# A change to a kernel

A Trainium2 kernel in raw Bass. Each change is traced through the code before it is run; then its result is given, and at the end why.

## The inputs

From the reference program:

~~~python
kernel_name = 'mk_prb_d1_jaxref_r8_d39e0a'
_drawn_inputs = setup_inputs
def setup_inputs(seed: int=0):
    np.random.seed(seed)
    _w = jnp.asarray
    def _L0_attn_setup():
        import jax, jax.numpy as jnp
        import numpy as np
        NUM_BUCKETS = 63
        def _rp_bucket(N):
            rel = jnp.arange(N)[None, :] - jnp.arange(N)[:, None]
            half = NUM_BUCKETS // 2
            return (jnp.clip(rel, -half, half) + half).astype(jnp.int32)
        key = jax.random.key(seed)
        ks = jax.random.split(key, 7)
        B, N, C, H = (4, 128, 128, 16)
        hd = C // H
        g = lambda k, shp, sc: jax.random.normal(k, shp, jnp.float32) * sc
        return {'x': g(ks[0], (B, N, C), 1.0), 'w_qkv': g(ks[1], (3 * C, C), C ** (-0.5)), 'w_proj': g(ks[2], (C, C), C ** (-0.5)), 'b_proj': jnp.zeros((C,), jnp.float32), 'rpe_q_table': g(ks[3], (H, hd, NUM_BUCKETS), 0.02), 'rpe_k_table': g(ks[4], (H, hd, NUM_BUCKETS), 0.02), 'rpe_v_table': g(ks[5], (H, NUM_BUCKETS, hd), 0.02)}
    _L0_attn_in = _L0_attn_setup()
    def _L0_ffn_setup():
        import jax, jax.numpy as jnp
        import numpy as np
        E = 64
        K = 6
        CAP = 64
        ROUTE_SCALE = 1.0
        key = jax.random.key(seed)
        ks = jax.random.split(key, 9)
        B, S, D, I = (2, 128, 128, 88)
        SI = 2 * I
        s = 0.02
        return {'x': jax.random.normal(ks[0], (B, S, D), jnp.float32), 'gate_w': jax.random.normal(ks[1], (E, D), jnp.float32) * s, 'gate_b': jnp.zeros((E,), jnp.float32), 'w1': jax.random.normal(ks[2], (E, I, D), jnp.float32) * s, 'w2': jax.random.normal(ks[3], (E, D, I), jnp.float32) * s, 'w3': jax.random.normal(ks[4], (E, I, D), jnp.float32) * s, 'ws1': jax.random.normal(ks[5], (SI, D), jnp.float32) * s, 'ws2': jax.random.normal(ks[6], (D, SI), jnp.float32) * s, 'ws3': jax.random.normal(ks[7], (SI, D), jnp.float32) * s}
    _L0_ffn_in = _L0_ffn_setup()
    _d = {'L0_attn_x': _L0_attn_in['x'], 'L0_attn_w_qkv': _L0_attn_in['w_qkv'], 'L0_attn_w_proj': _L0_attn_in['w_proj'], 'L0_attn_b_proj': _L0_attn_in['b_proj'], 'L0_attn_rpe_q_table': _L0_attn_in['rpe_q_table'], 'L0_attn_rpe_k_table': _L0_attn_in['rpe_k_table'], 'L0_attn_rpe_v_table': _L0_attn_in['rpe_v_table'], 'L0_ffn_gate_w': _L0_ffn_in['gate_w'], 'L0_ffn_gate_b': _L0_ffn_in['gate_b'], 'L0_ffn_w1': _L0_ffn_in['w1'], 'L0_ffn_w2': _L0_ffn_in['w2'], 'L0_ffn_w3': _L0_ffn_in['w3'], 'L0_ffn_ws1': _L0_ffn_in['ws1'], 'L0_ffn_ws2': _L0_ffn_in['ws2'], 'L0_ffn_ws3': _L0_ffn_in['ws3']}
    _x0 = _d['L0_attn_x']
    _d['L0_attn_x'] = jax.random.normal(jax.random.fold_in(jax.random.key(seed), 1), (4, 1024, 128), dtype=_x0.dtype)
    del _x0
    return _d
def setup_inputs(seed=0):
    import zlib
    import numpy as np
    out = dict(_drawn_inputs(seed))
    spreads = {'L0_attn_b_proj': (0.0, 0.367), 'L0_ffn_gate_b': (0.0, 0.8)}
    factors = {'L0_attn_rpe_q_table': 39.96,
     'L0_attn_rpe_k_table': 64.0,
     'L0_attn_rpe_v_table': 16.493,
     'L0_ffn_gate_w': 8.0,
     'L0_ffn_w1': 8.0,
     'L0_ffn_w2': 8.0,
     'L0_ffn_w3': 8.0,
     'L0_ffn_ws1': 8.0,
     'L0_ffn_ws2': 8.0,
     'L0_ffn_ws3': 8.0}
    for name, (base, spread) in spreads.items():
        noise = np.random.default_rng([zlib.crc32(name.encode()), seed]).standard_normal(out[name].shape)
        drawn = base * np.exp(spread * noise) if base else spread * noise
        out[name] = jnp.asarray(drawn.astype(out[name].dtype))
    for name, factor in factors.items():
        out[name] = (out[name] * factor).astype(out[name].dtype)
    return out
~~~

## The kernel

This version passes the check below. Parts that the changes do not touch are left out, as marked.

~~~python
from contextlib import ExitStack
import concourse.bass as bass
from concourse import mybir
F32 = mybir.dt.float32
BF16 = mybir.dt.bfloat16
I32 = mybir.dt.int32
ALU = mybir.AluOpType
ACT = mybir.ActivationFunctionType
AX = mybir.AxisListType
P = 128
COMBOS = 6
K_PART = [0, 0, 1, 1, 0, 2]
Q_PART = [0, 1, 0, 1, 2, 0]
TILE = 32
WIN = 3 * TILE
DIST = 4 * TILE - 1
ROW_M = 64
ROW_C = 67
ROW_K = 73
ROWS = 76
DROW = 1024 + 128
# ... lines 22 to 24 left out
def wait(eng, sem, value):
    if not isinstance(value, int) or value > 0:
        eng.wait_ge(sem, value)
# ... lines 28 to 33 left out
def value_kind(variant, s):
    if variant == 0:
        return 0
    if variant == 1:
# ... lines 38 to 45 stand in the diff
    G = T // 512
    H = 16
    HD = C // H
    HEADS = B * H
    NJ = N // P
    E = gate_b.shape[1]
    I = w1.shape[2]
    SC = float(HD) ** -0.5
    TOPK, CAP = 6, 64
# ... lines 55 to 57 left out
    with ctx:
        def sb(name, shape, dt=F32):
            return ctx.enter_context(nc.sbuf_tensor(name, shape, dt))
        def sem(name):
            return ctx.enter_context(nc.semaphore(name))
        def dram(name, shape, dt=F32):
            return nc.dram_tensor(name, shape, dt, kind="Internal").ap()
        q_stack = dram("q_stack", [H * HD, COMBOS, T], BF16)
# ... lines 66 to 72 stand in the diff
        dp_d = dram("dp_d", [DIST, DROW])
        xb_d = dram("xb_d", [E * CAP, C])
        yb_d = dram("yb_d", [E * CAP, C])
# ... lines 76 to 82 stand in the diff
        Qs = sb("Qs", [ROWS, 4, N], BF16)
        Ks = sb("Ks", [ROWS, 4, 2, N], BF16)
        Ksf = Ks[:, :, :, :].rearrange("p a b c -> p (a b c)")
        Qsf = Qs[:, :, :].rearrange("p a b -> p (a b)")
        tab = sb("tab", [ROWS, 4, 2, P], BF16)
        WT = sb("WT", [P, 4, NJ, WIN])
        Vst = sb("Vst", [P, 2, NJ, 8, 9])
        dq_e = sb("dq_e", [P, N])
        dq_s = sb("dq_s", [P, N])
        aj_e = sb("aj_e", [P, NJ, P])
        pa_s = sb("pa_s", [P, NJ, P])
        dp_e = sb("dp_e", [P, N])
        dp_s = sb("dp_s", [P, N])
# ... lines 96 to 99 left out
        ident = sb("ident", [P, P])
        zcol = sb("zcol", [P, 1])
# ... lines 102 to 104 left out
        yg = sb("yg", [P, TOPK, C])
# ... lines 106 to 108 left out
        ew2 = sb("ew2", [P, 2, 2 * C])
        exb = sb("exb", [P, 2, C])
        def cut(t, at, shape, dt=F32):
            n = 1
            for s in shape[1:]:
                n *= s
            w = n if dt == F32 else n // 2
            a = t[:, at:at + w]
            if dt != F32:
                a = a.bitcast(dt)
            names = " ".join("abcd"[:len(shape) - 1])
            kw = {"abcd"[k]: shape[k + 1] for k in range(len(shape) - 1)}
            return (a.rearrange(f"p ({names}) -> p {names}", **kw) if len(shape) > 2 else a), at + w
        at = 0
        LG, at = cut(PT, at, [P, NB, E])
        RB, at = cut(PT, at, [P, NB, E])
        RC, at = cut(PT, at, [P, NB, E])
        RD, at = cut(PT, at, [P, NB, E])
        ONf = ON[:, :, :].rearrange("p a b -> p (a b)")
        at = 0
        RV66, at = cut(ONf, at, [P, NB, E + 2])
        maskb, at = cut(ONf, at, [P, NB, E], BF16)
# ... lines 131 to 153 stand in the diff
        at = 0
        HG, at = cut(WTf, at, [P, 2, 512])
        wq_s, at = cut(WTf, at, [P, 3 * C + E])
        ws1_s, at = cut(WTf, at, [P, 2 * I])
        ws3_s, at = cut(WTf, at, [P, 2 * I])
        ws2_s, at = cut(WTf, at, [P, 2, C])
        bp_s, at = cut(WTf, at, [P, C])
        cqk, at = cut(WTf, at, [P, 2, 2 * H])
        st6, at = cut(WTf, at, [P, NB, 6])
        mean, at = cut(WTf, at, [P, NB])
# ... lines 164 to 189 stand in the diff
        xt_psum, xt_ready, qk_psum, qf_ready, kf_ready = (
            sem("xt_psum"), sem("xt_ready"), sem("qk_psum"), sem("qf_ready"), sem("kf_ready"))
        vg_psum, vg_copied = sem("vg_psum"), sem("vg_copied")
        sh_psum, sh_exp, sh_ready, z_psum, z_added = (
            sem("sh_psum"), sem("sh_exp"), sem("sh_ready"), sem("z_psum"), sem("z_added"))
        c_psum, cf_ready, cqk_scaled = sem("c_psum"), sem("cf_ready"), sem("cqk_scaled")
        q_cut, k_cut, c_cut, stacks_out = sem("q_cut"), sem("k_cut"), sem("c_cut"), sem("stacks_out")
        tv_psum, tv_ready, tabs_cut, tabs_out = (
            sem("tv_psum"), sem("tv_ready"), sem("tabs_cut"), sem("tabs_out"))
        route_max, route_exp, mask_ready, pos_psum, pos_read, idx_ready, wts_ready = (
            sem("route_max"), sem("route_exp"), sem("mask_ready"), sem("pos_psum"), sem("pos_read"),
            sem("idx_ready"), sem("wts_ready"))
        stack_in = [sem(f"stack_in{r}") for r in range(4)]
        wt_in = [sem(f"wt_in{r}") for r in range(4)]
# ... lines 204 to 207 left out
        dq_psum, dq_copied, dq_out, dq_in = sem("dq_psum"), sem("dq_copied"), sem("dq_out"), sem("dq_in")
        aj_psum, aj_copied, aj_out = sem("aj_psum"), sem("aj_copied"), sem("aj_out")
# ... lines 210 to 223 left out
        def iterations(eng, body):
# ... lines 225 to 230 left out
            with eng.Fori(HALF_LOOPS, LOOPS) as i:
                for r in range(4):
# ... lines 233 to 250 stand in the diff
            sp.dma_start(bp_s, b_proj.partition_broadcast(P)).then_inc(w_in, 16)
            sp.dma_start(gb_s, gate_b.partition_broadcast(P)).then_inc(w_in, 16)
# ... lines 253 to 264 stand in the diff
            sp.dma_start(dp_d[:, N:DROW], Z[0:DIST, 0:P]).then_inc(zeros_out, 16)
            sp.dma_start(pa_d.rearrange("(a p) n -> p a n", p=P), Z[:, :].rearrange("p (a n) -> p a n", n=P)).then_inc(zeros_out, 16)
            for n in range(E * CAP // 1024):
                sp.dma_start(xb_d[n * 1024:(n + 1) * 1024, :].rearrange("(p a) n -> p (a n)", p=P),
                             Z[:, :]).then_inc(zeros_out, 16)
            Zb = Z[0:H, :].bitcast(BF16)
# ... lines 271 to 298 stand in the diff
            def load_stacks(i, c):
                h, r = (4 * i + c) % HEADS, c % 4
                b, hh = batch_of(h), h % H
                tok = bass.ds(b * N, N)
                qs = q_stack.rearrange("(h d) n t -> h (d n) t", h=H)[bass.ds(hh, 1), :, tok].rearrange("a n t -> (a n) t")
                sp.dma_start(Qs[0:48, r, :], qs).then_inc(stack_in[r], 16)
                sp.dma_start(Qs[ROW_M:ROW_M + 9, r, :], q_far[bass.ds(hh, 1), :, tok].rearrange("a n t -> (a n) t")
                             ).then_inc(stack_in[r], 16)
                ks = k_stack.rearrange("(h d) n t -> h (d n) t", h=H)[bass.ds(hh, 1), :, tok].rearrange("a n t -> (a n) t")
                kf = k_far[bass.ds(hh, 1), :, tok].rearrange("a (v n) t -> n (a v) t", v=2)
                for v in range(2):
# ... lines 310 to 316 stand in the diff
            def window_out(c, i, part):
                h = 4 * i + c
                sp.wait_ge(s2_read, SLOTS * h + 8 * part + 8)
                wait(sp, pa_in, 16 * h)
                for s in range(4):
                    src = rows(PT[:, :], 0, PT[TILE * s:TILE * s + TILE, 0:1].ap)
                    base = PT[TILE * s:TILE * s + TILE, TILE * s + 4 * part * (N + P):TILE * s + 4 * part * (N + P) + WIN]
                    src = rows(base, base.offset, [list(base.ap[0]), [N + P, 4], [1, WIN]])
                    sp.dma_start(shear(s, 4 * part, 4 * part + 4, pa_d), src).then_inc(pa_out[part], 16)
            def iteration(i, c, peeled):
                h = 4 * i + c
                on = lambda n: (not peeled) or 0 <= c + n < HEADS
                if on(-1):
                    window_out(c - 1, i, 1)
                if on(3):
                    wait(sp, s2_ready, SLOTS * h)
                    load_stacks(i, c + 3)
                if on(-1):
                    sp.wait_ge(pa_out[0], 64 * h)
                    sp.wait_ge(pa_out[1], 64 * h)
                    wait(sp, dp_psum, h - 1)
                    sp.dma_start(pa_s[:, :, :], pa_d.rearrange("(a p) n -> p a n", p=P)).then_inc(pa_in, 16)
                if on(2):
                    sp.wait_ge(dq_copied, h + 3)
                    wait(sp, dq_in, 16 * (h + 2))
                    sp.dma_start(dq_d[:, 64:64 + N], dq_e[0:DIST, :]).then_inc(dq_out, 16)
                    sp.wait_ge(dq_out, 16 * (h + 3))
                    wait(sp, aj_psum, h + 2)
                    sp.dma_start(dq_s[0:DIST, :], rows(dq_d, 1, [[DROW + 1, DIST], [1, N]])).then_inc(dq_in, 16)
                    sp.wait_ge(aj_copied, h + 3)
                    if not peeled or c + 1 >= 0:
                        sp.wait_ge(wt_in[(c + 1) % 4], 64 * (i + (c + 1) // 4 + 1))
                    sp.dma_start(aj_d.rearrange("(a p) n -> p a n", p=P), aj_e[:, :, :]).then_inc(aj_out, 16)
                    sp.wait_ge(aj_out, 16 * (h + 3))
                    wait(sp, s2_ready, SLOTS * (h - 1))
# ... lines 352 to 390 left out
            with sp.Fori(0, G) as g:
                sp.wait_ge(pj_add, g + 1)
                sp.dma_start(ov[:, bass.ds(g * 4, 4), :], X[:, bass.ds(g * 4, 4), :]).then_inc(stored, 16)
# ... lines 394 to 461 stand in the diff
                for k in range(TOPK):
# ... lines 463 to 485 left out
        @block.tensor
# ... lines 487 to 529 stand in the diff
                mm(PS[:, m, :], trib, maskb[:, 8 * m:8 * m + 8, :].rearrange("p a e -> p (a e)"), stop=False)
# ... lines 531 to 700 left out
        @block.scalar
# ... lines 702 to 725 stand in the diff
            act.wait_ge(wts_ready, 1)
            act.wait_ge(pads_set, 1)
# ... lines 728 to 775 left out
        def _(dve):
            n = [0]
            def step(ins):
# ... lines 779 to 785 stand in the diff
            for a in range(2):
                ins = dve.tensor_copy(TV[:, :, 4 * a:4 * a + 4, :].rearrange("p h v d -> p v h d"),
                                      PS[:, a, :].rearrange("p (v h d) -> p v h d", v=4, h=H))
            ins.then_inc(tv_ready, 1)
            dve.wait_ge(x_in, 64)
            with dve.Fori(0, NB) as k:
                dve.bn_stats(st6[:, bass.ds(k, 1), :].rearrange("p a s -> p (a s)"),
                             X[:, bass.ds(k, 1), :].rearrange("p a c -> p (a c)")).then_inc(bn_done, 1)
            dve.wait_ge(bn_done, NB)
            step(dve.tensor_copy(tmpn[:, 0, :], st6[:, :, 1]))
            step(dve.tensor_tensor(mean, tmpn[:, 0, :], st6[:, :, 4], ALU.add))
            step(dve.tensor_tensor(tmpn[:, 0, :], tmpn[:, 0, :], st6[:, :, 4], ALU.subtract))
            step(dve.tensor_tensor(tmpn[:, 1, :], tmpn[:, 0, :], tmpn[:, 0, :], ALU.mult))
# ... lines 799 to 803 left out
            dve.sem_inc(stats_ready, 1)
# ... lines 805 to 834 stand in the diff
                    src = PS[:, 3 + a, 0:384].rearrange("p (q n) -> p q n", q=2)
                    for q in range(2):
                        dve.tensor_copy(
                            VRf[:, bass.ds(g // 2, 1), bass.ds((g % 2) * 4 + 2 * a + q, 1), :, :].rearrange("p b j h d -> p (b j h) d"),
# ... lines 839 to 857 stand in the diff
            dve.wait_ge(vg_copied, G)
# ... lines 859 to 907 left out
            def iteration(i, c, peeled):
                h = 4 * i + c
                on = lambda m: (not peeled) or 0 <= c + m < HEADS
                for s in range(SLOTS):
# ... lines 912 to 933 left out
                    if s == 4 and on(0):
# ... lines 935 to 937 left out
                        dve.tensor_tensor(Vst[:, c % 2, :, :, 0:HD], v.unsqueeze(2).broadcast_to([P, NJ, 8, HD]),
                                          t.unsqueeze(1).broadcast_to([P, NJ, 8, HD]), ALU.add).then_inc(v_ready, 1)
                    if s == 6 and on(-2):
                        hh = h - 2
                        dve.wait_ge(fin_psum, h - 1)
# ... lines 943 to 949 stand in the diff
                    if s == 9 and on(2):
                        dve.wait_ge(aj_psum, h + 3)
                        wait(dve, aj_out, 16 * (h + 2))
# ... lines 953 to 988 left out
def kernel(**inputs):
# ... lines 990 to 993 left out
    H, HD, NBK = a["attn_rpe_q_table"].shape
    C = H * HD
    E, D = a["ffn_gate_w"].shape
    I = a["ffn_w1"].shape[1]
# ... lines 998 to 1006 stand in the diff
            t[h, :, 0, h] = table[h, :, lower]
# ... lines 1008 to 1017 stand in the diff
            k = value_kind(v, s)
# ... lines 1019 to 1025 left out
    arrays = {
        "x": a["attn_x"],
        "wqkvg": np.concatenate([wqkv.T, a["ffn_gate_w"].T], axis=1),
        "w_proj": a["attn_w_proj"].T,
# ... lines 1030 to 1037 stand in the diff
        "w1": a["ffn_w1"].transpose(2, 0, 1),
        "w3": a["ffn_w3"].transpose(2, 0, 1),
        "w2": a["ffn_w2"].transpose(2, 0, 1),
        "ws1": a["ffn_ws1"].T,
        "ws3": a["ffn_ws3"].T,
# ... lines 1043 to 1049 stand in the diff
    }
    nc = bacc.Bacc("TRN2", target_bir_lowering=False, num_devices=1)
    args, feed = [], {}
    for name, v in arrays.items():
        v = np.ascontiguousarray(v)
        feed[f"in_{name}"] = v
        args.append(nc.dram_tensor(f"in_{name}", v.shape, mybir.dt.from_np(v.dtype), kind="ExternalInput").ap())
# ... lines 1057 to 1060 left out
~~~

## The check

Each version is built for the chip and then run in the instruction-level simulator with its race detector on. The run must end, and the outputs must be finite and agree with the reference within bounds. A version can fail by a data race, a semaphore race, a deadlock, NaN or inf, wrong values, a read of memory that it has not written, or a refusal by the build. The simulator fills memory that was never written with NaN and refuses most reads of bytes that still belong to an earlier tile.

## Change 1, to the kernel above

~~~diff
--- before.py
+++ after.py
@@ -38,8 +38,8 @@
         return 1
     r = {2: -1, 3: 4}.get(variant, variant - 4)
     return None if abs(s - r) <= 1 else (0 if s < r else 1)
-def program(nc, x, wqkvg, w_proj, b_proj, rk_far, rq_far, rk_rows, rq_rows, rv_rows, rv_far,
-            gate_b, w1, w3, w2, ws1, ws3, ws2, ident_c, tri_c, part_c, kconst_c, vmask_c, slot_c, out):
+def program(nc, x, wqkvg, w_proj, b_proj, rk_far, rq_far, rk_dist, rq_dist, rv_rows, rv_far,
+            gate_b, w1, w3, w2, ws1, ws3, ws2, ident_c, tri_c, kconst_c, vmask_c, slot_c, out):
     B, N, C = x.shape
     T = B * N
     NB = T // P
@@ -66,7 +66,7 @@
         k_stack = dram("k_stack", [H * HD, COMBOS, T], BF16)
         q_far = dram("q_far", [H, 9, T], BF16)
         k_far = dram("k_far", [H, 6, T], BF16)
-        tab_stack = dram("tab_stack", [48, H, 2, P], BF16)
+        tab_stack = dram("tab_stack", [H * HD, COMBOS, 2, P], BF16)
         dq_d = dram("dq_d", [DIST, DROW])
         aj_d = dram("aj_d", [N, P])
         pa_d = dram("pa_d", [N, P])
@@ -76,7 +76,7 @@
         X = sb("X", [P, NB, C])
         XNA = sb("XNA", [P, NB, C])
         VR = sb("VR", [P, B, H, NJ, HD])
-        ON = sb("ON", [P, NB, C])
+        ON = sb("ON", [P, max(NB, 32), C])
         TV = sb("TV", [P, H, 8, HD])
         PT = sb("PT", [P, TILE + NJ * N + TILE])
         accm = sb("accm", [P, 2, N])
@@ -131,23 +131,24 @@
         assert at <= NB * C
         accf = accm[:, :, :].rearrange("p a b -> p (a b)")
         prevb, at = cut(accf, 0, [P, NB, E], BF16)
-        at = 0
-        XN, at = cut(accf, at, [P, 4, C])
-        XT, at = cut(accf, at, [P, 512])
+        pas = pa_s[:, :, :].rearrange("p a b -> p (a b)")
+        XN, at = cut(accf, 0, [P, 4, C])
+        XT, at = cut(accf, at, [P, 2, 512])
         QF, at = cut(accf, at, [P, 512])
-        KF, at = cut(accf, at, [P, 512])
-        at = 0
-        CF, at = cut(dq_e, at, [P, 512])
-        QR, at = cut(dq_e, at, [P, 512])
-        at = 0
-        KR, at = cut(dp_e, at, [P, 512])
-        CR, at = cut(dp_e, at, [P, 512])
-        at = 0
-        QP, at = cut(dq_s, at, [P, 3, 512], BF16)
-        at = 0
-        KP, at = cut(dp_s, at, [P, 3, 512], BF16)
-        pas = pa_s[:, :, :].rearrange("p a b -> p (a b)")
-        CP, at = cut(pas, 0, [P, 3, 512], BF16)
+        CF, QR = dq_e[:, 0:512], dq_e[:, 512:N]
+        KR, CR = dp_e[:, 0:512], dp_e[:, 512:N]
+        QP = [cut(dq_s, 0, [P, 3, 512], BF16)[0]]
+        KP = [cut(dp_s, 0, [P, 3, 512], BF16)[0]]
+        CP = [cut(pas, 0, [P, 3, 512], BF16)[0]]
+        fz = 0
+        QP1, fz = cut(ONf, fz, [P, 3, 512], BF16)
+        KP1, fz = cut(ONf, fz, [P, 3, 512], BF16)
+        CP1, fz = cut(ONf, fz, [P, 3, 512], BF16)
+        QP.append(QP1)
+        KP.append(KP1)
+        CP.append(CP1)
+        KF, fz = cut(ONf, fz, [P, 512])
+        Z, fz = cut(ONf, fz, [P, 1024])
         aje = aj_e[:, :, :].rearrange("p a b -> p (a b)")
         EX, at = cut(aje, 0, [P, 2, 512])
         WTf = WT[:, :, :, :].rearrange("p a b c -> p (a b c)")
@@ -164,26 +165,28 @@
         rstd, at = cut(WTf, at, [P, NB])
         tmpn, at = cut(WTf, at, [P, 2, NB])
         assert at <= 3072
-        Vf = Vst[:, :, :, :, :].rearrange("p a b c d -> p (a b c d)")
+        ygf = yg[:, :, :].rearrange("p a b -> p (a b)")
         at = 0
-        gb_s, at = cut(Vf, at, [P, E])
-        slot_s, at = cut(Vf, at, [P, E])
-        trib, at = cut(Vf, at, [P, P], BF16)
-        oneb, at = cut(Vf, at, [P, P], BF16)
-        rmax, at = cut(Vf, at, [P, NB])
-        rsum, at = cut(Vf, at, [P, NB])
-        top8, at = cut(Vf, at, [P, NB, 8])
-        assert at <= 1152
+        gb_s, at = cut(ygf, at, [P, E])
+        slot_s, at = cut(ygf, at, [P, E])
+        trib, at = cut(ygf, at, [P, P], BF16)
+        oneb, at = cut(ygf, at, [P, P], BF16)
+        rmax, at = cut(ygf, at, [P, NB])
+        rsum, at = cut(ygf, at, [P, NB])
+        top8, at = cut(ygf, at, [P, NB, 8])
+        assert at <= TOPK * C
         vm_s = dp_s[0:2, 0:8 * P]
         ewf = ew[:, :, :].rearrange("p a b -> p (a b)")
         rvf_s = ewf[0:2, 0:C]
-        part_s = sb("part_s", [48, 2, 3])
+        tres = exb
+        tprt, _ = cut(ew2[:, :, :].rearrange("p a b -> p (a b)"), 0, [P, 3, 2, P], BF16)
         PS = ctx.enter_context(nc.psum_tensor("PS", [P, 8, 512], F32))
         MISC = PS[:, 6:8, :].rearrange("p a b -> p (a b)")
         w_in, x_in, c_in, tabs_in = sem("w_in"), sem("x_in"), sem("c_in"), sem("tabs_in")
-        zero_set, one_set, zeros_out = sem("zero_set"), sem("one_set"), sem("zeros_out")
+        zero_set, one_set, zeros_out, zcol_set, k_zeroed = (
+            sem("zero_set"), sem("one_set"), sem("zeros_out"), sem("zcol_set"), sem("k_zeroed"))
         psum_zeroed, pads_set, kconst_in = sem("psum_zeroed"), sem("pads_set"), sem("kconst_in")
-        dve_step, pool_step, cut_step = sem("dve_step"), sem("pool_step"), sem("cut_step")
+        dve_step, cut_step, tab_step = sem("dve_step"), sem("cut_step"), sem("tab_step")
         bn_done, max_step, rden_ready = sem("bn_done"), sem("max_step"), sem("rden_ready")
         stats_ready, rstd_ready = sem("stats_ready"), sem("rstd_ready")
         xn_ready, xna_copied = sem("xn_ready"), sem("xna_copied")
@@ -233,18 +236,41 @@
                     body(i, 2 + r, False)
             for h in range(HEADS - 2, HEADS + 2):
                 body(0, h, True)
+        def groups(eng, body):
+            body(0, 0)
+            if G > 2:
+                with eng.Fori(0, (G - 2) // 2) as k:
+                    body(2 * k + 1, 1)
+                    body(2 * k + 2, 0)
+            body(G - 1, 1)
+        def after(g, n=1):
+            return not isinstance(g, int) or g + n < G
         def batch_of(h):
             b = h // H
             return b if isinstance(h, int) else nc.s_assert_within(
                 b, 0, B - 1, skip_runtime_bounds_check_because="the loops' heads are below HEADS")
         def rows(t, offset, pattern):
             return bass.AP(t.tensor, offset, pattern)
+        STORES = 16 * (3 + 3 + 4)
         ZEROS = 16 * (5 + E * CAP // 1024 + 3 * (T // 1024))
         block = ctx.enter_context(nc.Block())
         @block.sync
         def _(sp):
+            def parts_out(dst, src, part, sem_):
+                for n in range(0, COMBOS, 2):
+                    a, b = part[n], part[n + 1]
+                    s = src[:, a:a + 1, :].ap
+                    view = bass.AP(src.tensor, src[:, a:a + 1, :].offset,
+                                   [list(s[0]), [(b - a) * src.ap[1][0], 2], list(s[-1])])
+                    sp.dma_start(dst[:, n:n + 2, :], view).then_inc(sem_, 16)
+            xv = x.rearrange("b (j p) c -> p (b j) c", p=P)
+            for g in range(4):
+                n = NB // 4
+                sp.dma_start(X[:, n * g:n * g + n, :], xv[:, n * g:n * g + n, :]).then_inc(x_in, 16)
+            for dst, src in ((tres[:, 0, :], rk_dist), (tres[:, 1, :], rq_dist), (ident[:, :], ident_c)):
+                sp.dma_start(dst, src).then_inc(tabs_in, 16)
             for dst, src in ((wq_s, wqkvg), (ws1_s, ws1), (ws3_s, ws3), (wp[:, :], w_proj),
-                             (ident[:, :], ident_c), (cqk[:, 0, :], rk_far), (cqk[:, 1, :], rq_far)):
+                             (cqk[:, 0, :], rk_far), (cqk[:, 1, :], rq_far)):
                 sp.dma_start(dst, src).then_inc(w_in, 16)
             sp.dma_start(ws2_s[0:I], ws2.rearrange("c i d -> i c d")).then_inc(w_in, 16)
             sp.dma_start(RV[0:DIST, :, :], rv_rows).then_inc(w_in, 16)
@@ -253,12 +279,10 @@
             sp.dma_start(slot_s, slot_c.partition_broadcast(P)).then_inc(w_in, 16)
             sp.dma_start(vm_s, vmask_c).then_inc(w_in, 16)
             sp.dma_start(rvf_s, rv_far).then_inc(w_in, 16)
-            xv = x.rearrange("b (j p) c -> p (b j) c", p=P)
-            for g in range(4):
-                n = NB // 4
-                sp.dma_start(X[:, n * g:n * g + n, :], xv[:, n * g:n * g + n, :]).then_inc(x_in, 16)
+            sp.wait_ge(tabs_cut, 1)
+            parts_out(tab_stack[:, :, 0, :], tprt[:, :, 0, :], K_PART, tabs_out)
+            parts_out(tab_stack[:, :, 1, :], tprt[:, :, 1, :], Q_PART, tabs_out)
             sp.wait_ge(zero_set, 1)
-            Z = dp_e
             sp.dma_start(dq_d[:, 0:N], Z[0:DIST, :]).then_inc(zeros_out, 16)
             sp.dma_start(dq_d[:, N:DROW], Z[0:DIST, 0:P]).then_inc(zeros_out, 16)
             sp.dma_start(dp_d[:, 0:N], Z[0:DIST, :]).then_inc(zeros_out, 16)
@@ -271,28 +295,20 @@
             for n in range(3):
                 for m in range(T // 1024):
                     sp.dma_start(q_far[:, n, m * 1024:(m + 1) * 1024], Zb[:, 0:1024]).then_inc(zeros_out, 16)
-            sp.wait_ge(zeros_out, ZEROS)
-            with sp.Fori(0, G) as g:
+            def stores(g, p):
                 tok = bass.ds(g * 512, 512)
                 sp.wait_ge(q_cut, g + 1)
-                for n, part in enumerate(Q_PART):
-                    sp.dma_start(q_stack[:, n, tok], QP[:, part, :]).then_inc(stacks_out, 16)
+                parts_out(q_stack[:, :, tok], QP[p], Q_PART, stacks_out)
                 sp.wait_ge(k_cut, g + 1)
-                for n, part in enumerate(K_PART):
-                    sp.dma_start(k_stack[:, n, tok], KP[:, part, :]).then_inc(stacks_out, 16)
+                parts_out(k_stack[:, :, tok], KP[p], K_PART, stacks_out)
                 sp.wait_ge(c_cut, g + 1)
-                for n in range(3):
-                    for m in range(2):
-                        sp.dma_start(q_far[:, 3 + 3 * m + n, tok],
-                                     CP[16 * m:16 * m + 16, n, :]).then_inc(stacks_out, 16)
-                        sp.dma_start(k_far[:, 3 * m + n, tok],
-                                     CP[32 + 16 * m:48 + 16 * m, n, :]).then_inc(stacks_out, 16)
-            sp.wait_ge(stacks_out, 24 * 16 * G)
-            sp.wait_ge(tabs_cut, 2)
-            for n, t in ((0, Ksf), (1, Qsf)):
-                sp.dma_start(tab_stack[:, :, n, :],
-                             t[0:48, 0:H * P].rearrange("p (h n) -> p h n", h=H)).then_inc(tabs_out, 16)
-            sp.wait_ge(tabs_out, 32)
+                for m in range(2):
+                    sp.dma_start(q_far[:, 3 + 3 * m:6 + 3 * m, tok], CP[p][16 * m:16 * m + 16, :, :]).then_inc(stacks_out, 16)
+                    sp.dma_start(k_far[:, 3 * m:3 * m + 3, tok], CP[p][32 + 16 * m:48 + 16 * m, :, :]).then_inc(stacks_out, 16)
+            groups(sp, stores)
+            sp.wait_ge(zeros_out, ZEROS)
+            sp.wait_ge(stacks_out, STORES * G)
+            sp.wait_ge(tabs_out, 96)
             sp.wait_ge(pads_set, 1)
             sp.wait_ge(kconst_in, 64)
             sp.wait_ge(wts_ready, 1)
@@ -310,7 +326,8 @@
                     sp.dma_start(Ks[0:48, r, v, :], ks).then_inc(stack_in[r], 16)
                 sp.dma_start(Ks[ROW_K:ROWS, r, :, :], kf).then_inc(stack_in[r], 16)
                 sp.dma_start(tab[0:48, r, :, :],
-                             tab_stack[:, bass.ds(hh, 1), :, :].rearrange("p a v n -> p (a v) n")).then_inc(stack_in[r], 16)
+                             tab_stack.rearrange("(h d) n v p -> h (d n) v p", h=H)[bass.ds(hh, 1), :, :, :].rearrange(
+                                 "a n v p -> (a n) v p")).then_inc(stack_in[r], 16)
             def shear(s, J0, J1, t):
                 return rows(t, (P * J0 + TILE * s) * P + TILE - 1,
                             [[P - 1, TILE], [P * P, J1 - J0], [1, WIN]])
@@ -394,68 +411,38 @@
             sp.wait_ge(stored, 16 * G)
         @block.gpsimd
         def _(pool):
-            n = [0]
-            def step(ins):
-                n[0] += 1
-                ins.then_inc(pool_step, 1)
-                pool.wait_ge(pool_step, n[0])
-            pool.memset(dp_e[:, :], 0.0).then_inc(zero_set, 1)
+            pool.memset(Z, 0.0).then_inc(zero_set, 1)
             pool.dma_start(trib, tri_c).then_inc(c_in, 16)
-            pool.dma_start(part_s[:, :, :], part_c).then_inc(c_in, 16)
             pool.memset(oneb, 1.0).then_inc(one_set, 1)
-            pool.wait_ge(c_in, 32)
-            pool.wait_ge(zeros_out, ZEROS)
-            zero_row = zcol[:, :].broadcast_to([P, 512])
-            step(pool.memset(zcol[:, :], 0.0))
-            with pool.Fori(0, G) as g:
-                pool.wait_ge(xn_ready, g + 1)
-                pool.tensor_copy(XNA[:, bass.ds(g * 4, 4), :], XN).then_inc(xna_copied, 1)
-                for m, (F, R, Pt, rdy, done, np_) in enumerate(
-                        ((KF, KR, KP, kf_ready, k_cut, P), (CF, CR, CP, cf_ready, c_cut, 64))):
-                    def gstep(ins, k):
-                        ins.then_inc(cut_step, 1)
-                        pool.wait_ge(cut_step, g * 8 + (4 * m + k))
-                    pool.wait_ge(rdy, g + 1)
-                    pool.wait_ge(stacks_out, 24 * 16 * g)
-                    gstep(pool.tensor_tensor(Pt[0:np_, 0, :], F[0:np_, :], zero_row[0:np_, :], ALU.add), 1)
-                    gstep(pool.tensor_tensor(R[0:np_, :], F[0:np_, :], Pt[0:np_, 0, :], ALU.subtract), 2)
-                    gstep(pool.tensor_tensor(Pt[0:np_, 1, :], R[0:np_, :], zero_row[0:np_, :], ALU.add), 3)
-                    gstep(pool.tensor_tensor(R[0:np_, :], R[0:np_, :], Pt[0:np_, 1, :], ALU.subtract), 4)
-                    pool.tensor_tensor(Pt[0:np_, 2, :], R[0:np_, :], zero_row[0:np_, :], ALU.add).then_inc(done, 1)
-            res = Ksf[0:48, 4 * N:8 * N].bitcast(F32)
-            prt = Ksf[0:48, 2 * N:4 * N]
-            mul = Qsf[0:48, 2 * N:4 * N]
-            for m, (src, dst) in enumerate(((rk_rows, Ksf), (rq_rows, Qsf))):
-                part = dst[0:48, 0:H * P]
-                pool.dma_start(res, src).then_inc(tabs_in, 16)
-                pool.wait_ge(tabs_in, 16 * (m + 1))
-                if m == 1:
-                    step(pool.tensor_scalar(res, res, SC, None, ALU.mult))
-                step(pool.tensor_copy(prt, res))
-                step(pool.tensor_tensor(res, res, prt, ALU.subtract))
-                step(pool.tensor_scalar(part, prt, part_s[:, m, 0:1], None, ALU.mult))
-                for k in (1, 2):
-                    step(pool.tensor_copy(prt, res))
-                    if k == 1:
-                        step(pool.tensor_tensor(res, res, prt, ALU.subtract))
-                    step(pool.tensor_scalar(mul, prt, part_s[:, m, k:k + 1], None, ALU.mult))
-                    ins = pool.tensor_tensor(part, part, mul, ALU.add)
-                    if k == 1:
-                        step(ins)
-                ins.then_inc(tabs_cut, 1)
-                pool.wait_ge(tabs_cut, m + 1)
-            pool.wait_ge(tabs_out, 32)
-            pool.wait_ge(wts_ready, 1)
+            pool.memset(Ks[:, :, :, :], 0.0).then_inc(k_zeroed, 1)
+            pool.wait_ge(k_zeroed, 1)
+            for r in range(4):
+                pool.dma_start(Ks[ROW_M:ROW_K, r, :, :], kconst_c).then_inc(kconst_in, 16)
             pool.memset(Qs[:, :, :], 1.0)
             pool.memset(tab[:, :, :, :], 0.0)
             for J in range(2):
                 pool.memset(Vst[:, J, :, :, :], 1.0)
+            pool.memset(zcol[:, :], 0.0).then_inc(zcol_set, 1)
+            pool.wait_ge(zcol_set, 1)
+            zero_row = zcol[:, :].broadcast_to([P, 512])
+            pool.wait_ge(c_in, 16)
+            def group(g, p):
+                pool.wait_ge(xn_ready, g + 1)
+                pool.tensor_copy(XNA[:, bass.ds(g * 4, 4), :], XN).then_inc(xna_copied, 1)
+                for m, (F, R, Pt, rdy, done, np_) in enumerate(
+                        ((KF, KR, KP[p], kf_ready, k_cut, P), (CF, CR, CP[p], cf_ready, c_cut, 64))):
+                    def gstep(ins, k):
+                        ins.then_inc(cut_step, 1)
+                        pool.wait_ge(cut_step, g * 6 + (3 * m + k))
+                    pool.wait_ge(rdy, g + 1)
+                    gstep(pool.tensor_tensor(R[0:np_, :], F[0:np_, :], Pt[0:np_, 0, :], ALU.subtract), 1)
+                    gstep(pool.tensor_tensor(Pt[0:np_, 1, :], R[0:np_, :], zero_row[0:np_, :], ALU.add), 2)
+                    gstep(pool.tensor_tensor(R[0:np_, :], R[0:np_, :], Pt[0:np_, 1, :], ALU.subtract), 3)
+                    pool.tensor_tensor(Pt[0:np_, 2, :], R[0:np_, :], zero_row[0:np_, :], ALU.add).then_inc(done, 1)
+            groups(pool, group)
+            pool.wait_ge(wts_ready, 1)
             pool.memset(PT[:, 0:TILE], 0.0)
-            pool.memset(PT[:, TILE + NJ * N:], 0.0)
-            pool.memset(Ks[:, :, :, :], 0.0).then_inc(pads_set, 1)
-            pool.wait_ge(pads_set, 1)
-            for r in range(4):
-                pool.dma_start(Ks[ROW_M:ROW_K, r, :, :], kconst_c).then_inc(kconst_in, 16)
+            pool.memset(PT[:, TILE + NJ * N:], 0.0).then_inc(pads_set, 1)
             pool.wait_ge(idx_ready, 1)
             pool.wait_ge(xna_copied, G)
             for blk in range(NB):
@@ -487,43 +474,53 @@
         def _(pe):
             def mm(o, l, r, start=True, stop=True):
                 return pe.matmul(o, l, r, start=start, stop=stop, skip_group_check=True)
-            pe.wait_ge(w_in, 16 * 14)
+            pe.wait_ge(w_in, 16 * 13)
+            pe.wait_ge(tabs_in, 48)
             for v in range(8):
                 ins = mm(PS[:, v // 4, (v % 4) * P:(v % 4 + 1) * P], vm_s[:, v * P:(v + 1) * P], rvf_s,
                          start=v % 4 == 0)
             ins.then_inc(tv_psum, 1)
             pe.wait_ge(tv_ready, 1)
             pe.wait_ge(cqk_scaled, 1)
-            with pe.Fori(0, G) as g:
+            def transposes(g):
                 pe.wait_ge(xn_ready, g + 1)
-                pe.wait_ge(z_added, g)
+                wait(pe, z_added, g - 1)
                 for q in range(4):
                     ins = pe.transpose(PS[:, 0, q * P:(q + 1) * P], XN[:, q, :], ident[:, :])
                 ins.then_inc(xt_psum, 1)
-                pe.wait_ge(xt_ready, g + 1)
-                pe.wait_ge(cf_ready, g)
-                mm(PS[:, 1, :], wq_s[:, 0:C], XT).then_inc(qk_psum, 1)
-                pe.wait_ge(sh_ready, 2 * g)
-                mm(PS[:, 2, :], wq_s[:, C:2 * C], XT).then_inc(qk_psum, 1)
-                pe.wait_ge(vg_copied, g)
-                for q in range(4):
-                    ins = mm(PS[:, 3 + q // 2, (q % 2) * 192:(q % 2) * 192 + 192], XT[:, q * P:(q + 1) * P],
-                             wq_s[:, 2 * C:3 * C + E], start=q % 2 == 0)
-                ins.then_inc(vg_psum, 1)
-                mm(PS[0:I, 5, :], ws1_s[:, 0:I], XT)
-                mm(PS[0:I, 6, :], ws3_s[:, 0:I], XT).then_inc(sh_psum, 1)
-                mm(PS[0:I, 7, :], ws1_s[:, I:2 * I], XT)
-                pe.wait_ge(kf_ready, g + 1)
-                mm(PS[0:I, 2, :], ws3_s[:, I:2 * I], XT).then_inc(sh_psum, 1)
-                pe.wait_ge(qf_ready, g + 1)
-                mm(PS[0:32, 1, :], cqk[:, 0, :], QF)
-                mm(PS[32:64, 1, :], cqk[:, 1, :], KF).then_inc(c_psum, 1)
+            def shared_out(g):
                 pe.wait_ge(sh_ready, 2 * g + 2)
                 for q in range(4):
                     for a in range(2):
                         ins = mm(PS[:, 0, q * P:(q + 1) * P], HG[0:I, a, q * P:(q + 1) * P], ws2_s[0:I, a, :],
                                  start=q == 0 and a == 0, stop=a == 1)
                 ins.then_inc(z_psum, 1)
+            def group(g, p):
+                XTp = XT[:, p, :]
+                pe.wait_ge(xt_ready, g + 1)
+                wait(pe, cf_ready, g)
+                mm(PS[:, 1, :], wq_s[:, 0:C], XTp).then_inc(qk_psum, 1)
+                wait(pe, vg_copied, g)
+                for q in range(4):
+                    ins = mm(PS[:, 3 + q // 2, (q % 2) * 192:(q % 2) * 192 + 192], XT[:, p, q * P:(q + 1) * P],
+                             wq_s[:, 2 * C:3 * C + E], start=q % 2 == 0)
+                ins.then_inc(vg_psum, 1)
+                if not isinstance(g, int) or g > 0:
+                    shared_out(g - 1)
+                mm(PS[:, 2, :], wq_s[:, C:2 * C], XTp).then_inc(qk_psum, 1)
+                mm(PS[0:I, 5, :], ws1_s[:, 0:I], XTp)
+                mm(PS[0:I, 6, :], ws3_s[:, 0:I], XTp).then_inc(sh_psum, 1)
+                mm(PS[0:I, 7, :], ws1_s[:, I:2 * I], XTp)
+                pe.wait_ge(kf_ready, g + 1)
+                mm(PS[0:I, 2, :], ws3_s[:, I:2 * I], XTp).then_inc(sh_psum, 1)
+                if after(g):
+                    transposes(g + 1)
+                pe.wait_ge(qf_ready, g + 1)
+                mm(PS[0:32, 1, :], cqk[:, 0, :], QF)
+                mm(PS[32:64, 1, :], cqk[:, 1, :], KF).then_inc(c_psum, 1)
+            transposes(0)
+            groups(pe, group)
+            shared_out(G - 1)
             pe.wait_ge(mask_ready, 1)
             pe.wait_ge(z_added, G)
             for m in range(NB // 8):
@@ -702,24 +699,33 @@
         def _(act):
             act.wait_ge(stats_ready, 1)
             act.activation(rstd, rstd, ACT.Sqrt).then_inc(rstd_ready, 1)
-            with act.Fori(0, G) as g:
+            def columns(g, p):
                 act.wait_ge(xt_psum, g + 1)
-                act.wait_ge(sh_psum, 2 * g)
-                act.activation(XT, PS[:, 0, :], ACT.Copy).then_inc(xt_ready, 1)
+                wait(act, sh_psum, 2 * g - 2)
+                act.activation(XT[:, p, :], PS[:, 0, :], ACT.Copy).then_inc(xt_ready, 1)
+            def group(g, p):
                 act.wait_ge(qk_psum, 2 * g + 1)
-                act.wait_ge(q_cut, g)
-                act.wait_ge(c_psum, g)
-                act.activation(QF, PS[:, 1, :], ACT.Copy, scale=SC).then_inc(qf_ready, 1)
+                wait(act, stacks_out, STORES * (g - 1))
+                wait(act, q_cut, g)
+                wait(act, c_psum, g)
+                act.activation(QF, PS[:, 1, :], ACT.Copy, scale=SC)
+                act.activation(QP[p][:, 0, :], PS[:, 1, :], ACT.Copy, scale=SC).then_inc(qf_ready, 1)
                 act.wait_ge(qk_psum, 2 * g + 2)
-                act.wait_ge(k_cut, g)
-                act.activation(KF, PS[:, 2, :], ACT.Copy).then_inc(kf_ready, 1)
-                act.wait_ge(sh_ready, 2 * g)
+                wait(act, k_cut, g)
+                act.activation(KF, PS[:, 2, :], ACT.Copy)
+                act.activation(KP[p][:, 0, :], PS[:, 2, :], ACT.Copy).then_inc(kf_ready, 1)
+                wait(act, sh_ready, 2 * g)
                 for a in range(2):
                     act.wait_ge(sh_psum, 2 * g + a + 1)
                     act.activation(EX[0:I, a, :], PS[0:I, 5 + 2 * a, :], ACT.Exp, scale=-1.0).then_inc(sh_exp, 1)
+                if after(g):
+                    columns(g + 1, 1 - p)
                 act.wait_ge(c_psum, g + 1)
-                act.wait_ge(c_cut, g)
-                act.activation(CF[0:64, :], PS[0:64, 1, :], ACT.Copy).then_inc(cf_ready, 1)
+                wait(act, c_cut, g)
+                act.activation(CF[0:64, :], PS[0:64, 1, :], ACT.Copy)
+                act.activation(CP[p][0:64, 0, :], PS[0:64, 1, :], ACT.Copy).then_inc(cf_ready, 1)
+            columns(0, 0)
+            groups(act, group)
             act.wait_ge(route_max, 1)
             act.activation(RB[:, :, :].rearrange("p a e -> p (a e)"), RB[:, :, :].rearrange("p a e -> p (a e)"),
                            ACT.Exp).then_inc(route_exp, 1)
@@ -779,7 +785,13 @@
                 n[0] += 1
                 ins.then_inc(dve_step, 1)
                 dve.wait_ge(dve_step, n[0])
-            dve.wait_ge(w_in, 16 * 14)
+            dve.wait_ge(tabs_in, 48)
+            step(dve.tensor_scalar(tres[:, 1, :], tres[:, 1, :], SC, None, ALU.mult))
+            for k in range(2):
+                step(dve.tensor_copy(tprt[:, k, :, :], tres[:, :, :]))
+                step(dve.tensor_tensor(tres[:, :, :], tres[:, :, :], tprt[:, k, :, :], ALU.subtract))
+            dve.tensor_copy(tprt[:, 2, :, :], tres[:, :, :]).then_inc(tabs_cut, 1)
+            dve.wait_ge(w_in, 16 * 13)
             dve.tensor_copy(identb[:, :], ident[:, :])
             dve.tensor_scalar(cqk[:, 1, :], cqk[:, 1, :], SC, None, ALU.mult).then_inc(cqk_scaled, 1)
             dve.wait_ge(tv_psum, 1)
@@ -805,30 +817,35 @@
             dve.wait_ge(rstd_ready, 1)
             step(dve.reciprocal(rstd, rstd))
             base = n[0]
-            PER = 10
-            with dve.Fori(0, G) as g:
+            def rows_of(g):
+                wait(dve, xt_psum, g)
+                wait(dve, xna_copied, g)
+                for q in range(4):
+                    ins = dve.tensor_scalar(XN[:, q, :], X[:, bass.ds(g * 4 + q, 1), :].rearrange("p a c -> p (a c)"),
+                                            mean[:, bass.ds(g * 4 + q, 1)], rstd[:, bass.ds(g * 4 + q, 1)],
+                                            ALU.subtract, ALU.mult)
+                ins.then_inc(xn_ready, 1)
+            def shared_add(g):
+                dve.wait_ge(z_psum, g + 1)
+                dve.tensor_tensor(X[:, bass.ds(g * 4, 4), :], X[:, bass.ds(g * 4, 4), :],
+                                  PS[:, 0, :].rearrange("p (q c) -> p q c", q=4), ALU.add).then_inc(z_added, 1)
+            PER = 9
+            def group(g, p):
                 k = [0]
                 def gstep(ins):
                     k[0] += 1
                     ins.then_inc(dve_step, 1)
                     dve.wait_ge(dve_step, g * PER + (base + k[0]))
-                dve.wait_ge(xt_psum, g)
-                dve.wait_ge(xna_copied, g)
-                for q in range(4):
-                    ins = dve.tensor_scalar(XN[:, q, :], X[:, bass.ds(g * 4 + q, 1), :].rearrange("p a c -> p (a c)"),
-                                            mean[:, bass.ds(g * 4 + q, 1)], rstd[:, bass.ds(g * 4 + q, 1)],
-                                            ALU.subtract, ALU.mult)
-                ins.then_inc(xn_ready, 1)
+                if after(g):
+                    rows_of(g + 1)
                 dve.wait_ge(xn_ready, g + 1)
                 dve.tensor_tensor(X[:, bass.ds(g * 4, 4), :], X[:, bass.ds(g * 4, 4), :],
                                   bp_s[:, :].unsqueeze(1).broadcast_to([P, 4, C]), ALU.add)
                 dve.wait_ge(qf_ready, g + 1)
-                dve.wait_ge(stacks_out, 24 * 16 * g)
-                gstep(dve.tensor_copy(QP[:, 0, :], QF))
-                gstep(dve.tensor_tensor(QR, QF, QP[:, 0, :], ALU.subtract))
-                gstep(dve.tensor_copy(QP[:, 1, :], QR))
-                gstep(dve.tensor_tensor(QR, QR, QP[:, 1, :], ALU.subtract))
-                dve.tensor_copy(QP[:, 2, :], QR).then_inc(q_cut, 1)
+                gstep(dve.tensor_tensor(QR, QF, QP[p][:, 0, :], ALU.subtract))
+                gstep(dve.tensor_copy(QP[p][:, 1, :], QR))
+                gstep(dve.tensor_tensor(QR, QR, QP[p][:, 1, :], ALU.subtract))
+                dve.tensor_copy(QP[p][:, 2, :], QR).then_inc(q_cut, 1)
                 dve.wait_ge(vg_psum, g + 1)
                 VRf = VR[:, :, :, :, :].rearrange("p b h j d -> p b j h d")
                 for a in range(2):
@@ -839,19 +856,21 @@
                             src[:, q, 0:C].rearrange("p (h d) -> p h d", h=H))
                     ins = dve.tensor_copy(LG[:, bass.ds(g * 4 + 2 * a, 2), :], src[:, :, C:C + E])
                 ins.then_inc(vg_copied, 1)
+                if not isinstance(g, int) or g > 0:
+                    shared_add(g - 1)
                 for a in range(2):
                     dve.wait_ge(sh_exp, 2 * g + a + 1)
                     gstep(dve.tensor_scalar(EX[0:I, a, :], EX[0:I, a, :], 1.0, None, ALU.add))
                     gstep(dve.reciprocal(EX[0:I, a, :], EX[0:I, a, :]))
-                    if a == 0:
-                        dve.wait_ge(z_psum, g)
                     gstep(dve.tensor_tensor(EX[0:I, a, :], PS[0:I, 5 + 2 * a, :], EX[0:I, a, :], ALU.mult))
                     dve.tensor_tensor(HG[0:I, a, :], PS[0:I, 6 if a == 0 else 2, :], EX[0:I, a, :], ALU.mult).then_inc(sh_ready, 1)
-                dve.wait_ge(z_psum, g + 1)
-                dve.tensor_tensor(X[:, bass.ds(g * 4, 4), :], X[:, bass.ds(g * 4, 4), :],
-                                  PS[:, 0, :].rearrange("p (q c) -> p q c", q=4), ALU.add).then_inc(z_added, 1)
-            assert k[0] == PER
+                assert k[0] == PER
+            rows_of(0)
+            groups(dve, group)
+            shared_add(G - 1)
             n[0] = base + PER * G
+            dve.wait_ge(zeros_out, ZEROS)
+            dve.wait_ge(stacks_out, STORES * G)
             def over_e(a):
                 return a.unsqueeze(2).broadcast_to([P, NB, E])
             dve.wait_ge(z_added, G)
@@ -943,7 +962,7 @@
                         o = MISC[:, 0:128].rearrange("p (a b) -> p a b", a=NJ)
                         dve.reciprocal(rden[:, :], o[:, :, HD]).then_inc(rden_ready, 1)
                         dve.wait_ge(rden_ready, h - 1)
-                        dst = ON[:, :, :].rearrange("p (b j) (h d) -> p b h j d", b=B, h=H)[
+                        dst = ON[:, 0:NB, :].rearrange("p (b j) (h d) -> p b h j d", b=B, h=H)[
                             :, bass.ds(batch_of(hh), 1), bass.ds(hh % H, 1), :, :].rearrange("p b h j d -> p (b h j) d")
                         dve.tensor_tensor(dst, o[:, :, 0:HD], rden[:, :].unsqueeze(2).broadcast_to([P, NJ, HD]),
                                           ALU.mult).then_inc(on_ready, 1)
@@ -998,9 +1017,8 @@
     f32 = np.float32
     def by_distance(table, sign):
         return table[..., np.clip(sign * (np.arange(P) - (DIST // 2)), -31, 31) + 31]
-    def stack_rows(table, sign):
-        t = by_distance(table, sign).transpose(1, 0, 2)
-        return np.repeat(t, COMBOS, axis=0).reshape(COMBOS * HD, H * P)
+    def rows_by_distance(table, sign):
+        return by_distance(table, sign).reshape(C, P)
     def far(table, lower, upper):
         t = np.zeros((H, HD, 2, H), f32)
         for h in range(H):
@@ -1008,10 +1026,6 @@
             t[h, :, 1, h] = table[h, :, upper]
         return t.reshape(C, 2 * H)
     wqkv = a["attn_w_qkv"]
-    part = np.zeros((COMBOS * HD, 2, 3), f32)
-    for r in range(COMBOS * HD):
-        part[r, 0, K_PART[r % COMBOS]] = 1
-        part[r, 1, Q_PART[r % COMBOS]] = 1
     vmask = np.zeros((2, 8, P), f32)
     for v in range(8):
         for s in range(4):
@@ -1030,8 +1044,8 @@
         "b_proj": a["attn_b_proj"].reshape(1, C),
         "rk_far": far(a["attn_rpe_k_table"], 0, NBK - 1),
         "rq_far": far(a["attn_rpe_q_table"], NBK - 1, 0),
-        "rk_rows": stack_rows(a["attn_rpe_k_table"], -1),
-        "rq_rows": stack_rows(a["attn_rpe_q_table"], 1),
+        "rk_dist": rows_by_distance(a["attn_rpe_k_table"], -1),
+        "rq_dist": rows_by_distance(a["attn_rpe_q_table"], 1),
         "rv_rows": by_distance(a["attn_rpe_v_table"].transpose(0, 2, 1), -1).transpose(2, 0, 1)[:DIST],
         "rv_far": np.stack([a["attn_rpe_v_table"][:, 0].reshape(C), a["attn_rpe_v_table"][:, NBK - 1].reshape(C)]),
         "gate_b": a["ffn_gate_b"].reshape(1, E),
@@ -1043,7 +1057,6 @@
         "ws2": a["ffn_ws2"].T.reshape(2, I, D),
         "ident_c": np.eye(P, dtype=f32),
         "tri_c": np.triu(np.ones((P, P), f32), 1),
-        "part_c": part,
         "kconst_c": kc,
         "vmask_c": vmask.reshape(2, 8 * P),
         "slot_c": (np.arange(E) * 64 + 1).astype(f32).reshape(1, E),
~~~

### Trace

1. The hunks in order.
- Signature and arguments: `rk_dist`, `rq_dist` replace the row tables; `part_c` goes.
- `tab_stack` becomes [128, 6, 2, 128]; `ON` gets `max(NB, 32)` blocks.
- Aliases: `XT` has two slots. `QP`, `KP`, `CP` are lists of two, with second slots, `KF` and `Z` in `ONf`. Routing constants move from `Vst` to `yg`; `tres` is `exb`, `tprt` is in `ew2`.
- Semaphores: `zcol_set`, `k_zeroed`, `tab_step` are new; `pool_step` goes.
- Helpers: `groups`, `after`, `STORES`.
- SP: load order, merged stores through `parts_out`, `tab_stack` view.
- Pool: early memsets, three cut steps per operand.
- PE: transposes of g+1 moved up, shared output deferred by one group.
- ACT: writes part 0 itself and waits `stacks_out`.
- DVE: table split, `rows_of`, `shared_add`, PER = 9.
- Host: tables; the `ON[:, 0:NB, :]` view is in DVE's `iteration`.

2. Sizes. T = 4096, NB = 32, G = 8. `ONf` has 4096 words: three slots of 768 give 2304, `KF` reaches 2816, `Z` 3840. It fits. `accf` has 2048: XN 512, XT 1024, QF 512, exactly full. `tprt` needs 384 of `ew2`'s 512 words. `ON` does not grow.

3. Do the counts agree? `w_in`: six in the loop, then ws2, RV, bp, gb, slot, vm, rvf make 13, as waited. `tabs_in` is 3 × 16 = 48. `tabs_out` is six DMAs, 96. `STORES` is 3 + 3 + 4 DMAs, 160. DVE steps per group: three for Q and three for each of two `a`, so 9. Pool's are 6.

4. Does `groups` cover each g with the right parity? body(0,0); k = 0..2 gives (1,1),(2,0) up to (5,1),(6,0); then (7,1). Each g once, p = g mod 2.

5. `parts_out` views. K_PART pairs (0,0), (1,1), (0,2) give steps 0, 0, 2 parts; Q_PART pairs (0,1), (0,1), (2,0) give +1, +1, −2 with the offset at part 2. The steps stay within a partition's row, in dim 1, and only the source repeats, which the DMA page permits. `tab_stack` rows read as h, (d n), matching `Qs[0:48]`. The host's `reshape(C, P)` gives row h·HD+d, and DVE scales only `tres[:, 1, :]`, the q table. Values agree.

6. PSUM bank 0. transposes(g+1) wait z_added ≥ g, so `shared_add(g-1)` has read it. `shared_out(g)` then runs in group g+1, behind `pe.wait_ge(xt_ready, g + 1)` of that group, after ACT's copy. Bank 1: the Q matmul waits cf_ready g, raised by the second of ACT's two reads. The c matmuls wait qf_ready g+1, raised likewise. Bank 2: the K matmul follows `shared_out(g-1)`, whose sh_ready 2g means DVE has read the previous ws3 product. That same wait frees banks 5, 6 and 7. Banks 3 and 4 wait vg_copied g. No conflict.

7. Can the pipeline deadlock? In group 0 DVE does rows_of(1) after xt_psum 1 and xna_copied 1; both come from transposes(0) and Pool's first copy. PE then reaches transposes(1) with xn_ready 2 met and z_added 0 skipped. ACT's columns(1) needs xt_psum 2, already coming. For g = 3, transposes(4) need z_added 3, made by DVE's shared_add(2) after z_psum 3, which PE issues earlier in group 3. Group 7 skips the lookahead and the tail does shared_out(7), shared_add(7). No cycle.

8. SBUF reuse. XT slot 1-p: columns(g+1) wait sh_psum 2g, past group g−1's last reader. XN: `rows_of` waits the transposes and Pool's copy. QF waits q_cut and c_psum. KF is written after k_cut g, and behind the earlier c_psum g. HG is rewritten after shared_add(g−1) has waited z_psum g. `ONf` routing data follow DVE's `zeros_out` and full `stacks_out` waits; whether another engine writes there first is in lines left out. `vm_s` shares `dp_s` with KP[0], but its matmuls precede qk_psum 2 on PE.

9. Now the second slots' release. Part 0 of QP[p] is written by ACT in group g after:
`wait(act, stacks_out, STORES * (g - 1))`
Group g−2 last used this slot, so the value is the count of groups 0..g−2. Does reaching 160·(g−1) mean those stores have landed? SP's `stores` has only `q_cut`, `k_cut` and `c_cut` waits, and no wait on `stacks_out` until `sp.wait_ge(stacks_out, STORES * G)` after all groups.

10. Hand run, g = 2, p = 0. ACT needs stacks_out ≥ 160, meaning group 0's ten DMAs. Group 1's QP[1] is cut by DVE, raising q_cut to 2. That needs qf_ready 2, from ACT's group 1, where the stacks_out value is 0 and the wait is skipped. SP then issues three q stores of group 1, worth 48 on the same semaphore, with nothing saying group 0's have completed. ACT's group 2 even waits q_cut ≥ 2 just after. So both groups can be in flight: 112 or more from group 0 plus up to 48 from group 1 can make 160, while a group 0 store still reads QP[0], KP[0] or CP[0].

11. Does queue order rescue it? The DMA page of the Trainium skill says completion is not FIFO per issuing engine, and that two DMAs in flight sharing one semaphore can meet a wait early. No other line closes it: c_cut ≥ 1 proves that Pool finished cutting group 0, not that SP's DMAs landed. Middle trip g = 5: threshold 640, with group 4's 160 likewise free to arrive. Last trip g = 7: threshold 960, the same. The old code waited for every earlier group before cutting group g, and group g's stores came after that cut, so its count was unambiguous.

12. Remaining places. Pool's KP and CP parts 1 and 2 and DVE's QP parts follow ACT's ready signals, so they inherit that one wait. `zeros_out` and `tabs_out` are waited only at their totals. The zero DMAs touch q_far 0..2 while group stores touch 3..8, disjoint. Pool's memsets of Qs, tab and Vst precede `zcol_set` and hence `pads_set`; kconst follows `k_zeroed`. Pool's R buffers are rewritten only after the other operand's `cut_step` waits.

13. Weighing. Layout, values, PSUM and liveness hold in the printed lines. What fails is the partial-count wait on `stacks_out`, which increments of two overlapping groups can meet; the overwrite of a slot still being stored is its consequence. The forecast is a semaphore race on `stacks_out`, first at ACT's group 2. The remaining doubt is whether the detector treats DMAs of one queue as completing in order.

Verdict before the run: it fails with a semaphore race (chance of passing: 24 in 100).

### Result

The version failed with a semaphore race.

~~~text
SemaphoreRace: Activation (I-9854) waits for semaphore $140 stacks_out >= 160, which can be met by SP (I-102) (incremented it to 16), SP (I-103) (incremented it to 32), SP (I-104) (incremented it to 48), SP (I-106) (incremented it to 64), SP (I-107) (incremented it to 80), SP (I-108) (incremented it to 96), SP (I-110) (incremented it to 112), SP (I-111) (incremented it to 128), SP (I-112) (incremented it to 144), SP (I-113) (incremented it to 160) and also by SP (I-110) (incremented it to 112), SP (I-111) (incremented it to 128), SP (I-112) (incremented it to 144), SP (I-113) (incremented it to 160), SP (I-130) (incremented it to 176), SP (I-135) (incremented it to 192), SP (I-140) (incremented it to 208), SP (I-142) (incremented it to 224), SP (I-143) (incremented it to 240), SP (I-144) (incremented it to 256): on hardware the wait may pass after either.
~~~

## Trying a fix

Steps 9 and 10 found it. The threshold 160 is `STORES * (g - 1)` at g = 2; I-102 to I-113 are group 0's stores, I-130 to I-144 group 1's q and k stores. Each slot needs its own semaphore, in every store, the ACT wait and both total waits.

~~~diff
--- before.py
+++ after.py
@@ -197,5 +197,6 @@
             sem("sh_psum"), sem("sh_exp"), sem("sh_ready"), sem("z_psum"), sem("z_added"))
         c_psum, cf_ready, cqk_scaled = sem("c_psum"), sem("cf_ready"), sem("cqk_scaled")
-        q_cut, k_cut, c_cut, stacks_out = sem("q_cut"), sem("k_cut"), sem("c_cut"), sem("stacks_out")
+        q_cut, k_cut, c_cut = sem("q_cut"), sem("k_cut"), sem("c_cut")
+        stacks_out = [sem(f"stacks_out{r}") for r in range(2)]
         tv_psum, tv_ready, tabs_cut, tabs_out = (
             sem("tv_psum"), sem("tv_ready"), sem("tabs_cut"), sem("tabs_out"))
@@ -299,14 +300,15 @@
                 tok = bass.ds(g * 512, 512)
                 sp.wait_ge(q_cut, g + 1)
-                parts_out(q_stack[:, :, tok], QP[p], Q_PART, stacks_out)
+                parts_out(q_stack[:, :, tok], QP[p], Q_PART, stacks_out[p])
                 sp.wait_ge(k_cut, g + 1)
-                parts_out(k_stack[:, :, tok], KP[p], K_PART, stacks_out)
+                parts_out(k_stack[:, :, tok], KP[p], K_PART, stacks_out[p])
                 sp.wait_ge(c_cut, g + 1)
                 for m in range(2):
-                    sp.dma_start(q_far[:, 3 + 3 * m:6 + 3 * m, tok], CP[p][16 * m:16 * m + 16, :, :]).then_inc(stacks_out, 16)
-                    sp.dma_start(k_far[:, 3 * m:3 * m + 3, tok], CP[p][32 + 16 * m:48 + 16 * m, :, :]).then_inc(stacks_out, 16)
+                    sp.dma_start(q_far[:, 3 + 3 * m:6 + 3 * m, tok], CP[p][16 * m:16 * m + 16, :, :]).then_inc(stacks_out[p], 16)
+                    sp.dma_start(k_far[:, 3 * m:3 * m + 3, tok], CP[p][32 + 16 * m:48 + 16 * m, :, :]).then_inc(stacks_out[p], 16)
             groups(sp, stores)
             sp.wait_ge(zeros_out, ZEROS)
-            sp.wait_ge(stacks_out, STORES * G)
+            for r in range(2):
+                sp.wait_ge(stacks_out[r], STORES // 2 * G)
             sp.wait_ge(tabs_out, 96)
             sp.wait_ge(pads_set, 1)
@@ -706,5 +708,5 @@
             def group(g, p):
                 act.wait_ge(qk_psum, 2 * g + 1)
-                wait(act, stacks_out, STORES * (g - 1))
+                wait(act, stacks_out[p], STORES // 2 * (g - p))
                 wait(act, q_cut, g)
                 wait(act, c_psum, g)
@@ -871,5 +873,6 @@
             n[0] = base + PER * G
             dve.wait_ge(zeros_out, ZEROS)
-            dve.wait_ge(stacks_out, STORES * G)
+            for r in range(2):
+                dve.wait_ge(stacks_out[r], STORES // 2 * G)
             def over_e(a):
                 return a.unsqueeze(2).broadcast_to([P, NB, E])
~~~

Before group g, slot p has had (g - p) / 2 groups of 160, so 80 * (g - p) is everything issued on its semaphore. Group g's own stores follow ACT's wait through `qf_ready` and `q_cut`. Each slot ends at 640. One more semaphore is needed, and a left-out use of `stacks_out` would break the build. A later fault in left-out code, perhaps around `ew2`, may have been hidden, but a pass is more likely. Chance of passing: 77 in 100.

The patched version passed the check.

The run confirms that one semaphore per slot, counted by `STORES // 2 * (g - p)`, ends the race, and the check found no second fault behind it; it was not run on a chip. The patch cures the fault, and stores of neighbouring groups may still overlap, at the price of one more semaphore. "Each slot needs its own semaphore" is too strong: an SP wait for group g−1's stores before group g's would also do, but gives up that overlap. The forecast's doubt about `ew2` was a guess at left-out code.

## Why change 1 failed

The earlier kernel waited for `24 * 16 * g` before cutting group g, whose own stores followed that cut, so no later increment could help.

The rule stands in the message and in the DMA page of the Trainium skill: completion is not FIFO per issuing engine, and two DMAs in flight sharing a semaphore can pass a wait early. By that page a chip could store wrong bytes; not run.

The trace in hindsight. Steps 9 to 11 decided it.

Step 10 is false in two places. "112 or more from group 0 plus up to 48": group 1's k and c stores can also arrive before the wait passes, since `kf_ready` and `cf_ready` of group 1 precede it on ACT, so up to 160; the message shows 64 + 96. "the value is 0 and the wait is skipped": group 1 runs inside `eng.Fori`, where g is not an int, so `wait` emits a wait for 0, met at once.

The first result settles step 13's doubt for this wait: the detector does not take the increments of SP's stores on `stacks_out` as landing in order. Step 8's routing reuse rested partly on left-out lines, as it said; the patched version passed with that reuse unchanged.

To carry over. When a change double-buffers DMA sources and relaxes a wait from all earlier groups to all but the last, check whether the newer group's increments on the same semaphore are ordered after the wait, or after the increments that the wait counts. If they are ordered after neither, the partial count names no particular group.
